# A change to a kernel

A Trainium2 kernel in raw Bass. Each change is traced through the code before it is run; then its result is given, and at the end why.

## The kernel

This version passes the check below. Parts that the changes do not touch are left out, as marked.

~~~python
from contextlib import ExitStack
import concourse.bass as bass
from concourse import mybir
ALU = mybir.AluOpType
ACT = mybir.ActivationFunctionType
AX_X = mybir.AxisListType.X
F32 = mybir.dt.float32
R32 = mybir.dt.float32r
BF16 = mybir.dt.bfloat16
U32 = mybir.dt.uint32
I32 = mybir.dt.int32
P = 128
# ... lines 13 to 22 left out
def await_(engine, sem, count):
    if not isinstance(count, int) or count > 0:
        engine.wait_ge(sem, count)
# ... lines 26 to 36 left out
    m = rows * (q - 4)
    return (down[0][:, m:m + rows], down[1][:, m:m + rows],
            raw[:, 2, n * m:n * (m + rows)].rearrange("p (m n) -> p m n", n=n))
def chain(engine, sem, per_batch):
    at = [0, 0]
    def begin(batch):
        at[:] = [batch, 0]
    def mark(ins):
        at[1] += 1
        ins.then_inc(sem, 1)
    def link(ins):
        mark(ins)
        engine.wait_ge(sem, at[0] * per_batch + at[1])
# ... lines 50 to 56 stand in the diff
    NT = S // P
    NC = C // P
    HT = H // NC
    E = t["rw"].shape[0]
    NPAIR = len(PART_PAIRS)
    ROW_MASK = NPAIR * D
    ROWS_S = ROW_MASK + 1
    ROWS_ST = ROWS_S + 2
    GROUPS, GH = H // 4, 4
    HH = H // 2
    GB = 4
    GT = GB * NT
    WHOLE, HALVES = routed_chunks(B * S, E, S)
    CHUNKS = WHOLE + HALVES
    STRIDE = region_rows(B * S, S)
    part_scr = nc.dram_tensor("part_scr", (2, 3, NC, P, S), BF16, kind="Internal").ap()
    mask_scr = nc.dram_tensor("mask_scr", (2, S), BF16, kind="Internal").ap()
    neg_scr = nc.dram_tensor("neg_scr", (2, 2 * HH, S), BF16, kind="Internal").ap()
    with ExitStack() as ctx:
# ... lines 76 to 79 left out
        def sem(name):
            return ctx.enter_context(nc.semaphore(name))
# ... lines 82 to 99 left out
        xhl = plan["high"][:]
# ... lines 101 to 124 left out
        trib, ones = sb("trib", [P, P], BF16), sb("ones", [P, P], BF16)
        chunk_at_i, chunk_at = sb("chunk_at_i", [P, CHUNKS], I32), sb("chunk_at", [P, 3, CHUNKS])
        free = x_sb[:].rearrange("p t c -> p (t c)")
        after = free[:, 0:CHUNKS * (E - 1)].rearrange("p (r e) -> p r e", e=E - 1)
        chunk_f = free[:, 2 * C:2 * C + 6 * CHUNKS].rearrange("p (a r) -> p a r", r=CHUNKS)
        few = free[:, 4 * C - 4:4 * C]
        s_ps = [ps(f"s_ps{i}", [P, S]) for i in range(3)]
        st_ps = [ps(f"st_ps{i}", [P, S]) for i in range(2)]
        misc = [ps(f"misc{i}", [P, 512]) for i in range(2)]
        oT = ps("oT", [P, 512])
        (w_in, rows_in, consts, consts_dve, w_cut, rw_ps, rw_cut, setup_sem, bcol_ps, bcol_ok, pads, x_in,
         a_ready, sq_done, s1_ready, mk_ready, xt_ps, xh_done, xl_done, xn_stored, cleared,
         qk_ps, qf_ready, r1_done, b1_done, b2_done, v_ps, v_out, vaug_done, mk_ps, mk_out,
# ... lines 138 to 151 stand in the diff
                "scattered"))
        AUG_DMAS = 2 * NPAIR + 2
        s_units = []
        for half_ in range(2):
            for q in reversed(range(NT)):
                keys = P * (q + 1)
                heads = S // keys
                s_units += [(q, h, heads, keys) for h in range(HH * half_, HH * (half_ + 1), heads)]
        st_units = []
        for g in range(GROUPS):
            for j in range(NT):
                heads = S // (S - P * j)
                st_units += [(g, j, h, heads) for h in range(0, GH, heads)]
# ... lines 165 to 220 left out
        def _(sp):
            end_reg, first_reg = (ctx.enter_context(sp.register(n)) for n in ("end", "first"))
            wst = qf[:].rearrange("p a (c n) -> p a c n", c=NC)
            def load_x(b):
                sp.dma_start(x_sb[:], t["x"][b].rearrange("(t p) c -> p t c", p=P)).then_inc(x_in, 16)
            load_x(0)
# ... lines 227 to 235 left out
            def store_norm(b):
                await_(sp, normed, b + 1)
                sp.dma_start(xn_dram[b].rearrange("(t p) c -> p t c", p=P), xn[:]).then_inc(xn_stored, 16)
            def fetch(b):
                await_(sp, scattered[b % 2], 16 * 2 * NT * (b // 2))
                await_(sp, xn_stored, 16 * (b + 1))
                sp.dma_start(xrow[:, b % 2], xn_dram[b].rearrange("(t p) c -> p t c", p=P)).then_inc(row_in[b % 2], 16)
            def fill_ends(experts):
                await_(sp, table_ready, 1)
                for e in experts:
                    sp.reg_load(end_reg, carry_i[0:1, e:e + 1])
                    end = sp.snap(end_reg)
                    sp.dma_start(expert_rows[bass.ds(end, S), :].rearrange("(t p) c -> p t c", p=P), zeros[:].to_broadcast([P, NT, C])
                                 ).then_inc(filled, 16)
# ... lines 250 to 257 left out
            def load_early():
                await_(sp, b1_done, 2 * NC * B)
                await_(sp, b2_done, 2 * NC * B)
                await_(sp, table_ready, 1)
# ... lines 262 to 268 left out
            def load_early_rows():
                sp.reg_load(first_reg, plan["row"][0:1, 0:1])
                row = sp.snap(first_reg)
                sp.dma_start(plan["raw"][:, 3 * 4 * C:].rearrange("p (t c) -> p t c", c=C),
                             expert_rows[bass.ds(row, S), :].rearrange("(t p) c -> p t c", p=P)
# ... lines 274 to 296 left out
            def body(i, par, tail, attend, maxima, project, norm):
                if maxima:
                    await_(sp, st_scored, NU * i)
                    await_(sp, qk_written[1], 16 * 2 * (i + 2))
                    load_aug(i + 1, 1 - par, 1)
                if attend:
                    load_neg(i, par, 1)
                if i == B:
                    for k in range(2):
                        await_(sp, scattered[k], 16 * 2 * NT * (B // 2))
                    await_(sp, filled, 16 * E)
                    load_early_rows()
                if tail:
                    await_(sp, o_normed, GROUPS * i)
# ... lines 311 to 316 stand in the diff
                if project:
                    store_parts(i + 2, 0)
                    await_(sp, qk_written[0], 16 * 2 * (i + 3))
                    store_masks(i + 2)
                if project:
                    if attend:
                        await_(sp, st_scored, NU * i + NU2)
                    load_aug(i + 2, par, 0)
                    store_parts(i + 2, 1)
                for b in scattered_in(i)[2:]:
                    fetch(b)
                if i == B - 2:
                    load_early()
                    fill_ends(range(E // 2))
                if maxima:
                    load_neg(i + 1, 1 - par, 0)
                for b in scattered_in(i + 1)[:2]:
                    fetch(b)
                if i == B - 1:
# ... lines 336 to 341 stand in the diff
            gp = nc.gpsimd
            gp.memset(identf[:], 1.0).then_inc(consts, 1)
            gp.memset(cmaskf, 0.0).then_inc(consts, 1)
            gp.memset(half[:], 0.5).then_inc(consts, 1)
            gp.memset(one[:], 1.0).then_inc(consts, 1)
            for k, value in enumerate((1.0 / C, LN1_EPS, -1.0)):
                gp.memset(norm_consts[:, k], value).then_inc(consts, 1)
            await_(pool, consts, 7)
            gp.affine_select(out=identf[:], in_=identf[:], compare_op=ALU.is_equal, fill=0.0, base=0,
                             pattern=[[-1, P]], channel_multiplier=1).then_inc(consts, 1)
            gp.affine_select(out=cmaskf[:, 0], in_=cmaskf[:, 0], compare_op=ALU.is_ge, fill=MASKED, base=0,
                             pattern=[[-1, P]], channel_multiplier=1).then_inc(consts, 1)
            gp.affine_select(out=cmaskf[:, 1], in_=cmaskf[:, 1], compare_op=ALU.is_ge, fill=MASKED, base=0,
# ... lines 355 to 362 left out
            def scatter(b, tiles):
                await_(pool, routes_ready, b // GB + 1)
                await_(pool, row_in[b % 2], 16 * (b // 2 + 1))
                for n in tiles:
                    for k in range(2):
                        at = plan["slot"][:, k, NT * b + n:NT * b + n + 1]
                        gp.indirect_dma_start(expert_rows, bass.IndirectOffsetOnAxis(ap=at, axis=0), xrow[:, b % 2, n],
# ... lines 370 to 457 left out
            def body(i, par, tail, attend, maxima, project, norm):
# ... lines 459 to 467 left out
                if project:
# ... lines 469 to 474 left out
                if project:
# ... lines 476 to 479 left out
                if project:
# ... lines 481 to 485 left out
                if project:
# ... lines 487 to 502 left out
        def _(act):
            fn = nc.scalar.activation
            def exps(b, u):
                g, j, h, heads = st_units[u]
                w = S - P * j
                await_(act, st_scored, NU * b + u + 1)
                if u == first_unit[g, j]:
                    await_(act, pv_done, NPV * b + NT * g + j - 1)
                fn(pT[:, j % 2, h:h + heads, 0:w], unit_view(column_bank(b, u), heads, w), ACT.Exp).then_inc(exp_done, 1)
            def copy_out(b, g):
                await_(act, pv_done, NPV * b + NT * (g + 1))
                await_(act, o_ps, GROUPS * b + g - 1)
                fn(oTs[:, g % 2], oT[:], ACT.Copy).then_inc(ot_copied, 1)
            def copy_neg(b, tt):
                await_(act, neg_ps[tt], b + 1)
                await_(act, neg_stored[tt], 16 * b)
# ... lines 519 to 524 stand in the diff
                await_(act, bcol_ok, 1)
                await_(act, qk_ps, 2 * NC * b + k + 1)
                if k == 0:
                    await_(act, b2_done, 2 * NC * b)
                await_(act, qk_written[k // 2], 32 * b)
                scale = float(D) ** -0.5 if u < NC else 1.0
                fn(parts[:, 0, u], misc[K_BANK[k]][:], ACT.Relu, bias=bcol[:, u:u + 1], scale=scale)
                fn(qf[:, u], misc[K_BANK[k]][:], ACT.Relu, bias=bcol[:, u:u + 1], scale=scale).then_inc(qf_ready, 1)
            def second_part(b, k):
                await_(act, r1_done, 2 * NC * b + k + 1)
                u = TILE_ORDER[k]
                fn(parts[:, 1, u], r1[:, u], ACT.Copy).then_inc(b1_done, 1)
            def key_ones(k):
                await_(act, ones_ready, 1)
                rows_ = k_aug[k][ROW_MASK:P].rearrange("p h (a n) -> p (h a) n", n=P)
                fn(rows_, ones[ROW_MASK:P].rearrange("p (o n) -> p o n", o=1).to_broadcast([P - ROW_MASK, H * S // P, P]),
                   ACT.Copy).then_inc(pads, 1)
            key_ones(0)
# ... lines 543 to 549 stand in the diff
            def body(i, par, tail, attend, maxima, project, norm):
                for s in range(NU):
                    if attend:
                        exps(i, s)
                    if s == AT_COPY[3] and tail:
                        copy_out(i - 1, 3)
                    if s == AT_NEG_OUT[1] and attend:
                        copy_neg(i, 1)
                    if s == AT_RELU and maxima:
                        await_(act, v_out, NT * (i + 2))
                        await_(act, pv_done, NPV * i)
                        fn(v_aug[1 - par][:, :, :, 0:D], vtmp[:].rearrange("p t (h d) -> p t h d", h=H),
                           ACT.Relu).then_inc(vaug_done, 1)
                    if s in AT_X and project:
                        x_high(i + 2, AT_X.index(s))
                    if s in AT_K and project:
                        tile_out(i + 2, AT_K.index(s))
                    if s in AT_SECOND and project:
# ... lines 568 to 570 left out
                    if s == AT_MASK and project:
# ... lines 572 to 589 left out
        def _(dve):
# ... lines 591 to 716 left out
            def ln_masks(b, h):
                if h == 0:
                    await_(dve, normed, b + 1)
                row_sums(xn, h).then_inc(mask_part, 1)
            mask_begin, mask_mark, mask, mask_end = chain(dve, chain_mask, 3)
            def ln_masks_end(b):
                mask_begin(b)
                await_(dve, mask_sum, b + 1)
                mask(vec.tensor_scalar(msk[:], s[MASK_SUM], 0.0, None, ALU.not_equal))
                await_(dve, mk_ps, b)
                mask_mark(vec.tensor_scalar(mq[:, b], msk[:], 0.0, INFINITE, ALU.is_equal, ALU.mult))
                mask_mark(vec.tensor_scalar(mk[:, 0], msk[:], 1.0, None, ALU.mult))
                vec.tensor_scalar(mk[:, 1], msk[:], 1.0, -MASKED, ALU.subtract, ALU.mult).then_inc(mk_ready, 1)
# ... lines 730 to 735 stand in the diff
                await_(dve, v_ps, NT * b + q + 1)
                if q == 0:
                    await_(dve, vaug_done, b)
                bank = misc[V_BANK[q]]
                vec.tensor_tensor(vtmp[:, q], bank[:, 0:C], bv_b[:], ALU.add)
                vec.tensor_tensor(logits[:, b, q], bank[:, C:C + E], rbias_b[:], ALU.add).then_inc(v_out, 1)
            def row_maximum(b, u):
                q, h, heads, keys = s_units[u]
                await_(dve, s_scored, NU * b + u + 1)
                vec.tensor_reduce(mx[:, q, h:h + heads], unit_view(s_ps[(NU * b + u) % 3], heads, keys), AX_X, ALU.max
                                  ).then_inc(s_max, 2)
            def minus_maxima(b, tt):
                m = mx[:, :, HH * tt:HH * (tt + 1)]
# ... lines 749 to 765 left out
            route_begin, _, route, route_end = chain(dve, chain_route, 16)
# ... lines 767 to 788 left out
            def second_pick(g):
                route(vec.tensor_tensor(pick[:, 1], across(countdown[:]), each(first_of[:, 1]), ALU.is_equal))
                vec.tensor_tensor(bothb[:, 0:GT], pick[:, 0], pick[:, 1], ALU.add).then_inc(both_ready, 1)
            def group_ranks(g):
                await_(dve, ranks_ready, g + 1)
                counts = misc[0][:, 0:(GT + 1) * E].rearrange("p (t e) -> p t e", e=E)
                route(vec.tensor_tensor(both[:], counts[:, 0:GT], across(carry[:]), ALU.add))
                vec.tensor_tensor(carry[:], counts[:, GT], carry[:], ALU.add).then_inc(ranks_read, 1)
                await_(dve, ranks_read, g + 1)
            def group_slots(g, a):
# ... lines 799 to 802 left out
                vec.tensor_copy(plan["slot"][:, :, GT * g:GT * (g + 1)], plan["slot_f"][:, :, GT * g:GT * (g + 1)]
                                ).then_inc(routes_ready, 1)
# ... lines 805 to 822 left out
            _, table_mark, table, _ = chain(dve, chain_table, 0)
# ... lines 824 to 863 left out
            def table_lookup(at, kind, skip, dst):
                shape = [P, CHUNKS, E - 1]
                ends, skip = (r[:, 0:E - 1].rearrange("p (o e) -> p o e", o=1).to_broadcast(shape)
                              for r in (ends_at[:, kind], skip))
# ... lines 868 to 883 left out
            def table_chunks():
# ... lines 885 to 892 left out
                vec.tensor_copy(plan["row"][:], chunk_f[:, 1]).then_inc(table_ready, 1)
            def body(i, par, tail, attend, maxima, project, norm):
                for s in range(NU):
# ... lines 896 to 902 left out
                    if project:
                        if i == -2 and s == 0:
                            for c in range(NC):
                                x_low(i + 2, c)
                        if i > -2 and s in AT_X_LOW:
                            x_low(i + 2, AT_X_LOW.index(s))
# ... lines 909 to 916 left out
                    if group_at(i) is not None:
                        if project:
# ... lines 919 to 967 left out
        def _(pe):
# ... lines 969 to 982 left out
            def transposes(b, c):
                for i in range(NT):
                    last = tp(misc[1 - c][:, P * i:P * (i + 1)], xn[:, i, P * c:P * (c + 1)], identf[:])
                last.then_inc(xt_ps, 1)
            def project_tile(b, k):
                u = TILE_ORDER[k]
                for c in range(NC):
                    last = three(misc[K_BANK[k]][:], [w[:, c, u] for w in wqk], [xhl[:, a, c] for a in range(2)],
                                 c == 0, c == NC - 1)
                last.then_inc(qk_ps, 1)
            def values(b, q):
                for c in range(NC):
                    last = three(misc[V_BANK[q]][:, 0:C + E], [xhl[:, a, c, P * q:P * (q + 1)] for a in range(2)],
# ... lines 996 to 1050 left out
            def ranks(g):
                await_(pe, both_ready, g + 1)
# ... lines 1053 to 1058 left out
                last.then_inc(ranks_ready, 1)
            def body(i, par, tail, attend, maxima, project, norm):
                for s in range(NU):
# ... lines 1062 to 1068 left out
                    if s == AT_ROWS[3] and tail:
                        await_(pe, v_out, NT * (min(i + 2, B) if isinstance(i, int) else i + 2))
                        await_(pe, o_normed, GROUPS * i - 2)
                        if group_at(i - 1) is not None:
                            await_(pe, ranks_read, group_at(i - 1) + 1)
                        output_rows(i - 1, 3)
                    if project:
# ... lines 1076 to 1086 left out
                        if s == AT_K[0]:
                            await_(pe, xl_done, NC * (b + 1))
# ... lines 1089 to 1101 left out
                    if s == AT_ROWS[0] and attend:
                        if project:
                            await_(pe, qf_ready, 2 * NC * b + 3)
                        await_(pe, o_normed, GROUPS * i)
                        if group_at(i) is not None and not project:
                            await_(pe, ranks_read, group_at(i) + 1)
                        output_rows(i, 0)
                    if s == AT_NEG[0] and maxima:
                        if project:
# ... lines 1111 to 1113 left out
                    if project:
# ... lines 1115 to 1122 left out
                    if s == AT_ROWS[1] and attend:
                        if project:
# ... lines 1125 to 1127 left out
                    if project:
# ... lines 1129 to 1135 left out
                    if s == AT_ROWS[2] and attend:
                        if project:
# ... lines 1138 to 1142 left out
                    if group_at(i) is not None and project and s == AT_RANK:
                        await_(pe, v_out, NT * (b + 1))
                        await_(pe, o_normed, GROUPS * i + 2)
                        ranks(group_at(i))
                    if group_at(i) is not None and not project and s == AT_RANK_LAST:
                        await_(pe, o_normed, GROUPS * i)
                        ranks(group_at(i))
                    if maxima:
                        row_scores(i + 1, 1 - par, s)
                    if tail and s < 2:
                        weigh(i - 1, 1 - par, GROUPS - 1, NT - 2 + s)
                    if attend:
                        column_scores(i, par, s)
                        for g in range(GROUPS):
                            for j in range(NT):
# ... lines 1158 to 1164 stand in the diff
    TILES = B * NT
    WHOLE, HALVES = routed_chunks(B * S, E, S)
    CHUNKS = WHOLE + HALVES
    STEPS = CHUNKS + B
    assert CHUNKS % 2 == 1 and WHOLE == 2 * B and HALVES >= 2
    ACC, GOT = 4, 3
    expert_results = nc.dram_tensor("expert_results", (WHOLE * S + HALVES * S // 2, C), F32, kind="Internal").ap()
    with ExitStack() as ctx:
        def sb(name, shape, dt=F32):
            return ctx.enter_context(nc.sbuf_tensor(name, shape, dt))
        def ps(name, shape, dt=F32):
            return ctx.enter_context(nc.psum_tensor(name, shape, dt))
        def sem(name):
            return ctx.enter_context(nc.semaphore("f_" + name))
# ... lines 1179 to 1183 left out
        w_dn = [early[2], [sb(f"w_dn_{s}", [P, NH, C], R32)[:] for s in "hl"]]
        xr = plan["raw"][:, 3 * NC * HID:].rearrange("p (t c) -> p t c", c=C)
        xc = [sb(f"xc{i}", [P, 2, NC, S], R32) for i in range(2)]
        hid = [[sb(f"hid_{s}{i}", [P, NH, S], R32) for s in "hl"] for i in range(2)]
        sil, hf = sb("sil", [P, 2, S]), sb("hf", [P, 2, S])
        yo = sb("yo", [P, NT, C])
        rows = sb("rows", [P, 4, NT, C])
        ident = sb("ident", [P, P])
        gamma_b, beta_b, fixed = sb("gamma_b", [P, C]), sb("beta_b", [P, C]), sb("fixed", [P, 5, NT])
        junk, vs = sb("junk", [P, NT, C], BF16), sb("vs", [P, NT])
        sm2 = sb("sm2", [P, 9, NT])
        gate = sb("gate", [P, 5, TILES])
        place_f, passed = sb("place_f", [P, 2, TILES]), sb("passed", [P, 2, TILES])
        place = sb("place", [P, 2, TILES], U32)
        gu = [ps(f"gu{i}", [P, 2, 512]) for i in range(2)]
        yp = ps("yp", [P, NT, C])
        xt = ps("xt", [P, NC, S])
# ... lines 1201 to 1206 stand in the diff
        (xt_ps, xh_done, xl_done, gu_ready, silu_done, h_done, hh_done, hl_done, y_ready, y_out,
         y_stored, stored, gate_chain, exp_ready, consts, final_chain, final_done, params_in, norm_in, res_in,
         sum_ready, res_ready, row_sums, mean_ready, centred, vs_done, out_chain, y_scaled, norm_read,
         norm_stored, placed) = [sem(n) for n in (
             "xt_ps xh_done xl_done gu_ready silu_done h_done hh_done hl_done y_ready y_out "
             "y_stored stored gate_chain exp_ready consts final_chain final_done params_in norm_in res_in "
             "sum_ready res_ready row_sums mean_ready centred vs_done out_chain y_scaled norm_read "
             "norm_stored placed").split()]
        def known(v):
            return isinstance(v, int)
        def width(n):
            return S // 2 if known(n) and WHOLE <= n < CHUNKS else S
        def piece(q, par):
            return weight_piece(q, w_raw[par], w_up[par], w_dn[par])
        def routed(engine, step):
# ... lines 1222 to 1226 left out
            for r in range(WHOLE, CHUNKS):
                step(r, r % 2, None, B if r < WHOLE + 2 else None)
        def shared(step):
            for c in range(B):
                step(CHUNKS + c, (CHUNKS + c) % 2, c)
        block = ctx.enter_context(nc.Block())
        @block.sync
        def _(sp):
            expert_reg = ctx.enter_context(sp.register("expert"))
            row_reg = ctx.enter_context(sp.register("row"))
            def load_w(k, par, w1, w3, w2):
                if not known(k) or k >= 2:
                    sp.wait_ge(w_low, (k - 1) * PIECES)
                for a, (w, parts) in enumerate(((w1, NC), (w3, NC), (w2, NH))):
                    sp.dma_start(w_raw[par][:, a].rearrange("p (c n) -> p c n", c=parts),
                                 w.rearrange("(c p) n -> p c n", p=P)).then_inc(w_in[par], 16)
            def load_shared(k):
                load_w(k, k % 2, t["sw1"][0], t["sw3"][0], t["sw2"][0])
            def load_routed(k, par):
                sp.reg_load(expert_reg, plan["expert"][0:1, bass.ds(k, 1)])
                e = sp.snap(expert_reg)
                load_w(k, par, *(t[n].rearrange("e c n -> (e c) n")[bass.ds(e * t[n].shape[1], t[n].shape[1]), :]
                                 for n in ("w1", "w3", "w2")))
            def chunk_rows(r):
                sp.reg_load(row_reg, plan["row"][0:1, bass.ds(r, 1)])
                row = sp.snap(row_reg)
                return expert_rows[bass.ds(row, width(r)), :]
            def load_x(n, src):
# ... lines 1255 to 1260 stand in the diff
                    sp.wait_ge(stored, 16 * (c - ACC + 1))
                sp.dma_start(acc[:, c % ACC], part_dram[c].rearrange("(t p) c -> p t c", p=P)
                             ).then_inc(acc_in[c % ACC], 16)
            def load_norm(pair):
                sp.wait_ge(norm_read, pair)
                for dst, src in ((out_y, part_dram), (out_sum, xn_dram)):
                    sp.dma_start(dst, src[pair - 1].rearrange("(t p) c -> p t c", p=P)).then_inc(norm_in, 16)
            def load_residual(pair):
                sp.dma_start(out_res, t["x"][pair - 1].rearrange("(t p) c -> p t c", p=P)).then_inc(res_in, 16)
            def store_norm(pair):
                sp.wait_ge(norm_read, pair + 1)
                sp.dma_start(part_dram[pair - 1].rearrange("(t p) c -> p t c", p=P), out_whole
                             ).then_inc(norm_stored, 16)
            def store_result(r):
                sp.wait_ge(y_out, r + 1)
                first = WHOLE * S + (r - WHOLE) * S // 2 if width(r) < S else r * S
                sp.dma_start(expert_results[bass.ds(first, width(r)), :].rearrange("(t p) c -> p t c", p=P),
                             yo[:, 0:width(r) // P]).then_inc(y_stored, 16)
            def store_out(c):
                sp.wait_ge(final_done, c + 1)
                sp.dma_start(out[c].rearrange("(t p) c -> p t c", p=P), acc[:, c % ACC]).then_inc(stored, 16)
            def store_half(h):
                sp.wait_ge(final_done, B + h)
                t_ = slice(NT // 2 * h, NT // 2 * (h + 1))
                sp.dma_start(out[B - 1].rearrange("(t p) c -> p t c", p=P)[:, t_], acc[:, (B - 1) % ACC, t_]
                             ).then_inc(stored, 16)
            def routed_step(r, par, begins, ends):
# ... lines 1288 to 1296 stand in the diff
                if par == 0 and begins is not None:
                    load_norm(begins)
                if known(r) and r == CHUNKS - 2:
                    load_shared(CHUNKS)
                elif not early and (not known(r) or r < CHUNKS - 2):
                    load_routed(r + 2, par)
                if par == 0 and begins is not None:
                    load_residual(begins)
                if par == 1 and ends is not None:
                    store_norm(ends)
            def shared_step(n, par, c):
                if c == 0:
# ... lines 1309 to 1316 stand in the diff
                    load_acc(c + 2)
            sp.sem_inc(norm_read, 1)
            sp.sem_inc(norm_stored, 16)
            load_x(1, chunk_rows(1))
            load_routed(1, 1)
            for dst, src in ((gamma_b, t["gamma"]), (beta_b, t["beta"])):
                sp.dma_start(dst[:], src.rearrange("(a n) -> a n", a=1).to_broadcast([P, C])).then_inc(params_in, 16)
            routed(sp, routed_step)
            shared(shared_step)
            store_out(B - 2)
            for h in range(2):
                store_half(h)
            sp.wait_ge(stored, 16 * (B + 1))
        @block.gpsimd
        def _(pool):
# ... lines 1332 to 1351 left out
            def gathers():
                for j in range(2 * NT):
                    pool.wait_ge(h_done, NH * CHUNKS + NH - 1 + j // 2)
                    gather(j // NT, j % NT)
                for c in range(2, B):
                    for i in range(NT):
                        pool.wait_ge(h_done, NH * (CHUNKS + c) + 1 + i)
# ... lines 1359 to 1402 left out
            pool.wait_ge(y_stored, 16 * CHUNKS)
            gathers()
        @block.scalar
        def _(act):
            fn = nc.scalar.activation
            def cut_high(k, half, pieces):
                for q in pieces:
                    high, _, raw = piece(q, half)
                    if q == 0:
                        act.wait_ge(w_in[half], 24 * (k - half) + 48)
                    fn(high, raw, ACT.Copy).then_inc(w_high, 1)
            def tile(n, par, m):
                act.wait_ge(gu_ready, NH * n + m + 1)
                w = width(n)
                fn(sil[:, m % 2, 0:w], gu[m % 2][:, 0, 0:w], ACT.Silu).then_inc(silu_done, 1)
# ... lines 1418 to 1424 stand in the diff
                tile(r, par, 0)
                x_high(r + 1, 1 - par)
                cut_high(r + 1, 1 - par, (0, 1))
                if par == 0 and ends is not None:
                    norm_scale(ends)
                if par == 1 and begins is not None:
                    norm_squares(begins)
                if not known(r) or r:
                    copy_result(r - 1)
                tile(r, par, 1)
                cut_high(r + 1, 1 - par, (2, 3))
                tile(r, par, 2)
                if not known(r) or r:
                    act.wait_ge(y_ready, r)
                cut_high(r + 1, 1 - par, (4, 5))
# ... lines 1440 to 1447 stand in the diff
                    tile(n, par, m)
            def norm_squares(pair):
                act.wait_ge(row_sums, pair)
                fn(outs[1], outs[0], ACT.Copy, scale=-1.0 / C).then_inc(mean_ready, 1)
                act.wait_ge(mean_ready, pair)
                for i in range(NT):
                    last = fn(junk[:, i], out_sum[:, i], ACT.Square, bias=sm2[:, 1, i:i + 1],
                              accum_out=vs[:, i:i + 1])
                last.then_inc(vs_done, 1)
            def copy_result(r):
                act.wait_ge(y_ready, r + 1)
                if not known(r) or r:
                    act.wait_ge(y_stored, 16 * r)
# ... lines 1461 to 1469 left out
            x_high(0, 0)
            routed(act, routed_step)
            shared(shared_step)
        @block.vector
        def _(dve):
            vec = nc.vector
            _, _, link, _ = chain(dve, gate_chain, 0)
            def tile(n, par, m):
                if not known(n) or NH * n + m >= 2:
                    dve.wait_ge(hl_done, NH * n + (m - 1))
                dve.wait_ge(silu_done, NH * n + m + 1)
                w = width(n)
                vec.tensor_tensor(hf[:, m % 2, 0:w], sil[:, m % 2, 0:w], gu[m % 2][:, 1, 0:w], ALU.mult
                                  ).then_inc(h_done, 1)
                dve.wait_ge(hh_done, NH * n + m + 1)
# ... lines 1485 to 1491 stand in the diff
                                      ALU.subtract).then_inc(xl_done, 1)
            def add_shared(c):
                dve.wait_ge(y_ready, CHUNKS + c + 1)
                dve.wait_ge(acc_in[c % ACC], 16 * (c // ACC + 1))
                at = acc[:, c % ACC]
                vec.tensor_tensor(at, yp[:], at, ALU.add).then_inc(y_out, 1)
            def norm_centre(pair):
                dve.wait_ge(params_in, 32)
                dve.wait_ge(sum_ready, pair)
                vec.tensor_reduce(outs[0], out_sum, AX_X, ALU.add).then_inc(row_sums, 1)
                dve.wait_ge(mean_ready, pair)
                for i in range(NT):
                    last = vec.scalar_tensor_tensor(out_y[:, i], out_sum[:, i], sm2[:, 1, i:i + 1], gamma_b[:],
# ... lines 1505 to 1519 left out
            def routed_step(r, par, begins, ends):
                tile(r, par, 0)
                x_low(r + 1, 1 - par)
                if known(r) and r == 2:
# ... lines 1524 to 1526 left out
                for m in range(1, NH):
                    tile(r, par, m)
            def complete(c, k):
                if k == 0:
                    dve.wait_ge(gathered[c % GOT], 16 * 2 * NT * (c // GOT + 1))
                    if c < B - 1:
                        dve.wait_ge(y_out, CHUNKS + c + 1)
                    else:
                        dve.wait_ge(acc_in[c % ACC], 16 * (c // ACC + 1))
                else:
                    dve.wait_ge(final_chain, c + 1)
                for i in range(NT):
                    at = acc[:, c % ACC, i]
                    last = vec.scalar_tensor_tensor(at, got[:, c % GOT, k, i],
                                                    gate[:, 3 + k, NT * c + i:NT * c + i + 1], at,
                                                    ALU.mult, ALU.add)
                last.then_inc(final_done if k and c < B - 1 else final_chain, 1)
            def add_half(h):
                dve.wait_ge(final_chain, B + 1)
                dve.wait_ge(y_ready, STEPS + h)
                t_ = slice(NT // 2 * h, NT // 2 * (h + 1))
                at = acc[:, (B - 1) % ACC, t_]
# ... lines 1549 to 1556 stand in the diff
                if c:
                    add_shared(c - 1)
                if c == B - 1:
                    complete(B - 2, 0)
                for m in range(1, NH):
                    tile(n, par, m)
            link(vec.tensor_tensor(gate[:, 0], plan["best"][:, 1], plan["best"][:, 0], ALU.subtract))
            dve.wait_ge(exp_ready, 1)
            link(vec.tensor_scalar(gate[:, 2], gate[:, 1], 1.0, None, ALU.add))
            link(vec.reciprocal(gate[:, 3], gate[:, 2]))
            link(vec.tensor_tensor(gate[:, 4], gate[:, 1], gate[:, 3], ALU.mult))
            x_low(0, 0)
            region_places()
            routed(dve, routed_step)
            shared(shared_step)
            complete(B - 2, 1)
            for k in range(2):
                complete(B - 1, k)
            for h in range(2):
                add_half(h)
        @block.tensor
        def _(pe):
# ... lines 1579 to 1584 stand in the diff
                for c in range(NC):
                    for i in range(width(n) // P):
                        last = tp(xt[:, c, P * i:P * (i + 1)], xr[:, i, P * c:P * (c + 1)], ident[:])
                    last.then_inc(xt_ps, 1)
            def up(n, m, par, wpar):
                if not known(n) or NH * n + m >= 2:
                    pe.wait_ge(h_done, NH * n + (m - 1))
                for a in range(2):
                    k = 0
                    for c in range(NC):
                        for x, y in PRODUCTS:
                            last = mm(gu[m % 2][:, a, 0:width(n)], w_up[wpar][x][:, a, c, P * m:P * (m + 1)],
                                      xc[par][:, y, c, 0:width(n)], start=k == 0, stop=k == 3 * NC - 1)
                            k += 1
                last.then_inc(gu_ready, 1)
            def down(n, par, wpar):
                pe.wait_ge(hl_done, NH * (n + 1))
                if not known(n) or n:
                    pe.wait_ge(y_out, n)
                for i in range(width(n) // P):
                    j = 0
                    for m in range(NH):
                        for x, y in PRODUCTS:
                            last = mm(yp[:, i], hid[par][x][:, m, P * i:P * (i + 1)], w_dn[wpar][y][:, m],
                                      start=j == 0, stop=j == 3 * NH - 1)
                            j += 1
                    if known(n) and n == STEPS - 1 and i == NT // 2 - 1:
                        last.then_inc(y_ready, 1)
                last.then_inc(y_ready, 1)
            def routed_step(r, par, begins, ends):
                pe.wait_ge(w_low, PIECES * r + 4)
                pe.wait_ge(xl_done, NC * (r + 1))
                up(r, 0, par, par)
                transposes(r + 1)
                if not known(r) or r:
                    pe.wait_ge(w_low, PIECES * r)
                    down(r - 1, 1 - par, 1 - par)
                for m in range(1, NH):
                    up(r, m, par, par)
# ... lines 1624 to 1633 stand in the diff
                for m in range(1, NH):
                    up(n, m, par, wpar)
            pe.wait_ge(consts, 7)
            transposes(0)
            routed(pe, routed_step)
            shared(shared_step)
            down(STEPS - 1, (STEPS - 1) % 2, CHUNKS % 2)
def program(nc, t, out):
    B, S, C = t["x"].shape
# ... lines 1643 to 1648 stand in the diff
    with (nc.sbuf_tensor("slot", [P, 2, B * NT], U32) as slot, nc.sbuf_tensor("best", [P, 2, B * NT], F32) as best,
          nc.sbuf_tensor("chunk_expert", [P, chunks], I32) as chunk_expert,
          nc.sbuf_tensor("slot_f", [P, 2, B * NT], F32) as slot_f, nc.sbuf_tensor("turns", [P, 4, E], F32) as turns,
          nc.sbuf_tensor("chunk_row", [P, chunks], I32) as chunk_row,
          nc.sbuf_tensor("early_raw", [P, 4 * 4 * C], F32) as early_raw,
          nc.sbuf_tensor("early_high", [P, 2, C // P, S], R32) as early_high,
          nc.sbuf_tensor("early_low", [P, 2, C // P, 2 * C], R32) as early_low,
          nc.sbuf_tensor("early_down", [P, 2, NT * C], R32) as early_down,
          nc.semaphore("early_w_in") as w_in, nc.semaphore("early_w_high") as w_high,
          nc.semaphore("early_w_low") as w_low, nc.semaphore("early_x_in") as x_in):
# ... lines 1659 to 1666 stand in the diff
        "w2": "L0_ffn_w2", "sw1": "L0_ffn_sw1", "sw3": "L0_ffn_sw3", "sw2": "L0_ffn_sw2"}
def kernel(**inputs):
    import numpy as _np
    import concourse.bacc as _bacc
    from concourse import mybir as _mybir
    from concourse.bass_utils import run_bass_kernel_spmd as _run
    nc = _bacc.Bacc("TRN2", target_bir_lowering=False, num_devices=1)
    arrays, args = {}, {}
    for short, name in _INS.items():
        a = _np.ascontiguousarray(inputs[name])
        arrays[f"in_{name}_dram"] = a
        args[short] = nc.dram_tensor(f"in_{name}_dram", a.shape, _mybir.dt.from_np(a.dtype), kind="ExternalInput").ap()
    out = nc.dram_tensor("out_0_dram", args["x"].shape, F32, kind="ExternalOutput").ap()
# ... lines 1680 to 1682 left out
~~~

## The check

Each version is built for the chip and then run in the instruction-level simulator with its race detector on. The run must end, and the outputs must be finite and agree with the reference within bounds. A version can fail by a data race, a semaphore race, a deadlock, NaN or inf, wrong values, a read of memory that it has not written, or a refusal by the build. The simulator fills memory that was never written with NaN and refuses most reads of bytes that still belong to an earlier tile. The race detector takes semaphore waits and drains, with what follows from them, as order. Queue order serves between TensorE's matmuls and transposes, except in the row-tile case below; on another engine it does not order a compute instruction's write after an earlier compute instruction's read, whatever the distance. It also counts as data races, when nothing orders them, two engines on one PSUM bank and 32-partition quadrant, reads included; two matmuls from different row tiles of one tiling mode into one bank and quadrant; and two Pool instructions in which different Q7 cores both read or both write the same 16 partitions, the cores being counted from each operand's start partition. A wait on an engine's compute instruction covers its earlier compute instructions. Most reads of SBUF or PSUM bytes last written under another tensor's name are refused, padding included.

## Change 1, to the kernel above

~~~diff
--- before.py
+++ after.py
@@ -50,7 +50,7 @@
     def end():
         assert at[1] == per_batch, tuple(at)
     return begin, mark, link, end
-def attention_phase(nc, t, part_dram, xn_dram, expert_rows, plan):
+def attention_phase(nc, t, part_dram, xn_dram, parts_dram, expert_rows, plan):
     B, S, C = t["x"].shape
     H = 16
     D = C // H
@@ -138,14 +138,14 @@
          mk_stored, s_scored, s_max, st_scored, exp_done, pv_done, ot_copied, o_ps, o_normed,
          y_stored, chain_ln, chain_small, chain_mask, mean_part, mean_ready, var_part, r0_ready, d1_ready, r1_ready, root_ready,
          rd_ready, mask_part, mask_sum, ones_ready, chain_rest, chain_neg, chain_norm, chain_quot, q_ready, normed,
-         both_ready, ranks_ready, ranks_read, routes_ready, table_ready, chain_route, chain_table, filled) = [sem(n) for n in (
+         both_ready, ranks_ready, ranks_read, routes_ready, table_ready, chain_route, chain_table, filled, xhl_stored) = [sem(n) for n in (
              "w_in rows_in consts consts_dve w_cut rw_ps rw_cut setup_sem bcol_ps bcol_ok pads x_in a_ready "
              "sq_done s1_ready mk_ready xt_ps xh_done xl_done xn_stored cleared qk_ps "
              "qf_ready r1_done b1_done b2_done v_ps v_out vaug_done mk_ps mk_out mk_stored s_scored s_max "
              "st_scored exp_done pv_done ot_copied o_ps o_normed y_stored chain_ln chain_small chain_mask mean_part mean_ready var_part r0_ready d1_ready r1_ready root_ready "
              "rd_ready mask_part mask_sum ones_ready chain_rest chain_neg chain_norm chain_quot "
              "q_ready normed both_ready ranks_ready ranks_read routes_ready table_ready chain_route chain_table "
-             "filled").split()]
+             "filled xhl_stored").split()]
         qk_written, aug_loaded, nm_ready, neg_ps, neg_out, neg_stored, neg_loaded, row_in, scattered = (
             [sem(f"{n}{i}") for i in range(2)] for n in (
                 "qk_written", "aug_loaded", "nm_ready", "neg_ps", "neg_out", "neg_stored", "neg_loaded", "row_in",
@@ -311,6 +311,9 @@
                     sp.dma_start(part_dram[i - 1].rearrange("(t p) c -> p t c", p=P), y[:]).then_inc(y_stored, 16)
                 if project:
                     store_norm(i + 2)
+                if project:
+                    await_(sp, xl_done, NC * (i + 3))
+                    sp.dma_start(parts_dram[i + 2], xhl[:].bitcast(F32)).then_inc(xhl_stored, 16)
                 if norm and (not isinstance(i, int) or i + 4 < B):
                     await_(sp, a_ready, i + 4)
                     load_x(i + 4)
@@ -336,6 +339,7 @@
                     fill_ends(range(E // 2, E))
             iterations(sp, body)
             await_(sp, xn_stored, 16 * B)
+            await_(sp, xhl_stored, 16 * B)
             await_(sp, y_stored, 16 * B)
         @block.gpsimd
         def _(pool):
@@ -519,6 +523,7 @@
                 fn(negT[:, tt], misc[1][0:2 * HH, 0:S // 2].bitcast(BF16), ACT.Copy).then_inc(neg_out[tt], 1)
             def x_high(b, c):
                 await_(act, xt_ps, NC * b + c + 1)
+                await_(act, xhl_stored, 16 * b)
                 fn(xhl[:, 0, c], misc[1 - c][:], ACT.Copy).then_inc(xh_done, 1)
             def tile_out(b, k):
                 u = TILE_ORDER[k]
@@ -543,7 +548,7 @@
             def early_high(q):
                 high, _, raw = weight_piece(q, *early_weights(plan, C))
                 await_(act, v_ps, NT * B)
-                await_(act, xl_done, NC * B)
+                await_(act, xhl_stored, 16 * B)
                 await_(act, qk_ps, 2 * NC * B)
                 await_(act, plan["w_in"], 48)
                 fn(high, raw, ACT.Copy).then_inc(plan["w_high"], 1)
@@ -730,6 +735,7 @@
                 mask_end()
             def x_low(b, c):
                 await_(dve, xh_done, NC * b + c + 1)
+                await_(dve, xhl_stored, 16 * b)
                 vec.tensor_tensor(xhl[:, 1, c], misc[1 - c][:], xhl[:, 0, c].bitcast(F32), ALU.subtract
                                   ).then_inc(xl_done, 1)
             def values_out(b, q):
@@ -1158,7 +1164,7 @@
                                 if last_unit[g, j] + 2 == s:
                                     weigh(i, par, g, j)
             iterations(pe, body)
-def ffn_phase(nc, t, part_dram, xn_dram, expert_rows, plan, out):
+def ffn_phase(nc, t, part_dram, xn_dram, parts_dram, expert_rows, plan, out):
     B, S, C = t["x"].shape
     E, _, HID = t["w1"].shape
     NT, NC, NH = S // P, C // P, HID // P
@@ -1201,6 +1207,7 @@
         outs = [sm2[:, k] for k in range(9)]
         out_y, out_sum, out_res, out_whole = (rows[:, k] for k in range(4))
         w_in = [plan["w_in"], sem("w_in")]
+        parts_in = sem("parts_in")
         w_high, w_low, xr_in = plan["w_high"], plan["w_low"], plan["x_in"]
         acc_in = [sem(f"acc_in{i}") for i in range(ACC)]
         gathered = [sem(f"gathered{i}") for i in range(GOT)]
@@ -1255,6 +1262,10 @@
                 if not known(n) or n:
                     sp.wait_ge(xt_ps, NC * n)
                 sp.dma_start(xr[:, 0:width(n) // P], src.rearrange("(t p) c -> p t c", p=P)).then_inc(xr_in, 16)
+            def load_parts(c):
+                n = CHUNKS + c
+                sp.wait_ge(gu_ready, NH * (n - 1))
+                sp.dma_start(xc[n % 2][:].bitcast(F32), parts_dram[c]).then_inc(parts_in, 16)
             def load_acc(c):
                 sp.wait_ge(norm_stored, 16 * (c + 2))
                 if c >= ACC:
@@ -1288,9 +1299,9 @@
                 early = width(r) < S and r < CHUNKS - 2
                 if early:
                     load_routed(r + 2, par)
-                if known(r) and r >= CHUNKS - 2:
-                    load_x(r + 2, xn_dram[r + 2 - CHUNKS])
-                else:
+                if known(r) and r == CHUNKS - 1:
+                    load_parts(0)
+                if not known(r) or r < CHUNKS - 2:
                     load_x(r + 2, chunk_rows(r + 2))
                 if not known(r) or r:
                     store_result(r - 1)
@@ -1309,8 +1320,8 @@
                     store_result(CHUNKS - 1)
                     load_acc(0)
                     load_acc(1)
-                if c < B - 2:
-                    load_x(n + 2, xn_dram[c + 2])
+                if c < B - 1:
+                    load_parts(c + 1)
                 if c >= 2:
                     store_out(c - 2)
                 if c < B - 2:
@@ -1418,7 +1429,7 @@
                 act.wait_ge(h_done, NH * n + m + 1)
                 fn(hid[par][0][:, m, 0:w], hf[:, m % 2, 0:w], ACT.Copy).then_inc(hh_done, 1)
             def x_high(n, par):
-                for c in range(NC):
+                for c in range(0 if known(n) and n == CHUNKS else NC):
                     act.wait_ge(xt_ps, NC * n + c + 1)
                     fn(xc[par][:, 0, c, 0:width(n)], xt[:, c, 0:width(n)], ACT.Copy).then_inc(xh_done, 1)
             def routed_step(r, par, begins, ends):
@@ -1440,8 +1451,6 @@
                 tile(r, par, 3)
             def shared_step(n, par, c):
                 tile(n, par, 0)
-                if c < B - 1:
-                    x_high(n + 1, 1 - par)
                 if c == 0:
                     copy_result(CHUNKS - 1)
                 for m in range(1, NH):
@@ -1485,7 +1494,7 @@
                 vec.tensor_tensor(hid[par][1][:, m, 0:w], hf[:, m % 2, 0:w], hid[par][0][:, m, 0:w].bitcast(F32),
                                   ALU.subtract).then_inc(hl_done, 1)
             def x_low(n, par):
-                for c in range(NC):
+                for c in range(0 if known(n) and n == CHUNKS else NC):
                     dve.wait_ge(xh_done, NC * n + c + 1)
                     w = width(n)
                     vec.tensor_tensor(xc[par][:, 1, c, 0:w], xt[:, c, 0:w], xc[par][:, 0, c, 0:w].bitcast(F32),
@@ -1549,8 +1558,6 @@
                 vec.tensor_tensor(at, yp[:, t_], at, ALU.add).then_inc(final_done, 1)
             def shared_step(n, par, c):
                 tile(n, par, 0)
-                if c < B - 1:
-                    x_low(n + 1, 1 - par)
                 if c >= 2:
                     for k in range(2):
                         complete(c - 2, k)
@@ -1579,6 +1586,8 @@
             mm, tp = nc.tensor.matmul, nc.tensor.transpose
             PRODUCTS = ((0, 0), (0, 1), (1, 0))
             def transposes(n):
+                if known(n) and n == CHUNKS:
+                    return
                 pe.wait_ge(xr_in, 16 * (n + 1))
                 if not known(n) or n:
                     pe.wait_ge(xl_done, NC * n)
@@ -1624,10 +1633,8 @@
             def shared_step(n, par, c):
                 wpar = CHUNKS % 2
                 pe.wait_ge(w_low, PIECES * CHUNKS + 4)
-                pe.wait_ge(xl_done, NC * (n + 1))
+                pe.wait_ge(parts_in, 16 * (c + 1))
                 up(n, 0, par, wpar)
-                if c < B - 1:
-                    transposes(n + 1)
                 if c < 2:
                     pe.wait_ge(w_low, PIECES * (CHUNKS + c))
                 down(n - 1, 1 - par, wpar if c else 1 - wpar)
@@ -1643,6 +1650,7 @@
     E, NT = t["rw"].shape[0], S // P
     part_dram = nc.dram_tensor("attention_sum", (B, S, C), F32, kind="Internal").ap()
     xn_dram = nc.dram_tensor("layernorm_rows", (B, S, C), F32, kind="Internal").ap()
+    parts_dram = nc.dram_tensor("layernorm_parts", (B, P, 2, C // P, S), F32, kind="Internal").ap()
     rows = E * region_rows(B * S, S)
     expert_rows = nc.dram_tensor("expert_rows", (rows, C), F32, kind="Internal").ap()
     chunks = sum(routed_chunks(B * S, E, S))
@@ -1659,8 +1667,8 @@
         plan = {"slot": slot, "best": best, "expert": chunk_expert, "row": chunk_row, "slot_f": slot_f,
                 "turns": turns, "raw": early_raw, "high": early_high, "low": early_low, "down": early_down,
                 "w_in": w_in, "w_high": w_high, "w_low": w_low, "x_in": x_in}
-        attention_phase(nc, t, part_dram, xn_dram, expert_rows, plan)
-        ffn_phase(nc, t, part_dram, xn_dram, expert_rows, plan, out)
+        attention_phase(nc, t, part_dram, xn_dram, parts_dram, expert_rows, plan)
+        ffn_phase(nc, t, part_dram, xn_dram, parts_dram, expert_rows, plan, out)
 _INS = {"x": "L0_attn_x", "wq": "L0_attn_Wq", "bq": "L0_attn_bq", "wk": "L0_attn_Wk", "bk": "L0_attn_bk",
         "wv": "L0_attn_Wv", "bv": "L0_attn_bv", "gamma": "L0_attn_gamma", "beta": "L0_attn_beta",
         "rw": "L0_ffn_router_w", "rb": "L0_ffn_experts_bias", "w1": "L0_ffn_w1", "w3": "L0_ffn_w3",
~~~

### Trace

1. Hunks in order.
 - `attention_phase` gains the argument `parts_dram`.
 - Semaphore `xhl_stored` is added to both name lists, last in each.
 - SP `body` stores `xhl` to `parts_dram[i + 2]` after `xl_done`.
 - SP's tail waits for `xhl_stored` at 16·B.
 - ACT `x_high` gains a wait on `xhl_stored`.
 - ACT `early_high` swaps an `xl_done` wait for `xhl_stored`.
 - DVE `x_low` gains a wait on `xhl_stored`.
 - `ffn_phase` gains the argument, and semaphore `parts_in` is created.
 - `load_parts(c)` writes `xc[n % 2]`.
 - `routed_step` on SP drops the last two `load_x` calls and calls `load_parts(0)` at r = CHUNKS-1.
 - `shared_step` on SP calls `load_parts(c + 1)` for c < B-1.
 - ACT and DVE skip `x_high`/`x_low` for n = CHUNKS and lose their shared-step calls.
 - PE `transposes` returns for n = CHUNKS, and its shared-step call goes.
 - PE's shared step waits for `parts_in` instead of `xl_done`.
 - `program` allocates `parts_dram` and passes it.

2. Shapes of the store and load. `early_high` is `[P, 2, C // P, S]` R32, `parts_dram[b]` is `[P, 2, C // P, S]` F32, and `xc` is `[P, 2, NC, S]` R32. With `.bitcast(F32)` on the SBUF side both DMAs are F32 to F32, so neither casts. That matters because the Trainium skill (DMA page) allows a cast only from GpSimd and counts any float32r destination as one. Whether the builder objects to float32r matmul operands filled by a DMA through an F32 view, the Trainium skill does not say; no printed line refuses it.

3. Can `xhl` be overwritten while the store reads it? For batch b the store is issued after `await_(sp, xl_done, NC * (i + 3))`, which is NC·(b+1). The next writers, `x_high(b+1, c)` and `x_low(b+1, c)`, wait for `xhl_stored` at 16·(b+1). Trips: b=0 waits for 0 and is skipped; b=1 waits for 16; b=B-1 waits for 16·(B-1). `early_high`, which reuses these bytes, waits for 16·B, and that implies `xl_done` at NC·B. Reads by PE beside a DMA read are harmless. The overwrite hazard is closed by the new waits.

4. Can two stores be in flight on `xhl_stored`? Store b+1 needs `xl_done` at NC·(b+2), which needs `x_low(b+1, ·)`, which has waited for 16·(b+1). So store b has landed before store b+1 is issued; every wait value has one meaning.

5. Does SP stall for ever at the new `xl_done` wait? It stands after `store_norm(i + 2)` and before `load_x(i + 4)`, `store_parts` and `load_aug(i + 2, ...)`. `x_low(i+2)` needs `xh_done`, then `xt_ps`, then `xn` of batch i+2, already normed for `store_norm`. The later SP work serves the projections of i+2, which follow `xl_done`, or later norms. At i=-2 DVE runs `x_low` at s=0. Some slot constants are left out, so slot positions are not checked; no printed line forms a cycle.

6. DRAM order between phases: SP's tail waits for `xhl_stored` at 16·B, all B stores, before the attention block ends. Every slab is therefore written before `load_parts` reads it.

7. Removed transposes. For n = CHUNKS, `transposes`, `x_high` and `x_low` all skip, and the shared-step calls for n > CHUNKS are gone. The last `load_x` is for CHUNKS-1, issued at r = CHUNKS-3, since `r < CHUNKS - 2`. The last wait for `xl_done` is NC·CHUNKS at most, from routed r = CHUNKS-1, and x_low(0..CHUNKS-1) supplies exactly that. `xr_in` and `xt_ps` stay consistent.

8. Is `xc[n % 2]` free when `load_parts` writes it? It waits for `gu_ready` at NH·(n-1), so every `up` through n-2 is complete. For n = CHUNKS (odd) the buffer is `xc[1]`, last read by up(CHUNKS-2). For n = CHUNKS+1 it is `xc[0]`, last read by up(CHUNKS-1). ACT's and DVE's writes came before those matmuls through `xl_done`. The data overlap is closed.

9. Does that wait block SP? At shared c it needs up(CHUNKS+c-1) complete. DVE's tiles there may need `add_shared(c-2)`, whose `load_acc(c-2)` was issued at shared step c-4 or, for the first two, at c=0. PE needs `parts_in` 16·c, from a load issued earlier. No cycle appears.

10. Can two `load_parts` be in flight on `parts_in`? It is one semaphore, and PE waits `pe.wait_ge(parts_in, 16 * (c + 1))`.
 - Load 0 is issued at r = CHUNKS-1. At shared c=0 SP first runs `store_result(CHUNKS - 1)`, which waits for `y_out` at CHUNKS. That comes from `copy_result(CHUNKS-1)`, after down(CHUNKS-1), which PE issues after its wait for `parts_in` 16. So load 0 has landed before load 1 is issued.
 - Load 1 (n = CHUNKS+1) is issued at c=0. Next on SP is `load_acc(2)`, waiting only for `norm_stored`.
 - At c=1 SP reaches `load_parts(2)`, n = CHUNKS+2, which waits for `gu_ready` at NH·(CHUNKS+1): up(CHUNKS) complete. up(CHUNKS) waited for `parts_in` 16 only, that is, load 0. The wait for 32 precedes up(CHUNKS+1, 0), which this `gu_ready` value does not cover.
 So nothing makes load 1 land before load 2 is issued.

11. Is that harmless because both DMAs sit on SP's queue? The Trainium skill (DMA page) says a DMA's 16 engines finish independently, that completion is not FIFO per issuing engine, and that two DMAs in flight on one semaphore can let a wait pass before the earlier has landed. Starting from 16, load 1 and load 2 can each contribute part of the next 16, so `parts_in >= 32` can be met with part of `xc[0]` still unwritten. The same holds between loads 2 and 3: up(CHUNKS+1) gates load 3 and proves only load 1; SP's `store_out(0)` comes after load 3. For loads 2 and 3 alike, load c+1's `gu_ready` wait covers up(CHUNKS+c-1), which proves load c-1 and not load c.

12. Does the trip exist? `load_parts(2)` needs B ≥ 3; `GB = 4` groups batches by four, so it does. The neighbouring rings differ: `load_x` waits for `xt_ps` at NC·n, which proves the previous `xr_in` load, and `acc_in` has one semaphore for each of four buffers.

13. Weighing. The attention side is ordered and the phase boundary is closed. The fault present on every schedule is the unordered pair of increments on `parts_in`, first at the wait for 32. It would also leave up(CHUNKS+1) unordered with load 1's bytes, but the ambiguous wait is its form. The remaining doubt is the float32r operand filled by DMA. The forecast is a semaphore race on `parts_in`.

Verdict before the run: it fails with a semaphore race (chance of passing: 14 in 100).

### Result

The version failed with a semaphore race.

~~~text
SemaphoreRace: PE (I-22669) waits for semaphore $193 f_parts_in >= 32, which can be met by SP (I-18585) (incremented it to 32) and also by SP (I-18589) (incremented it to 48): on hardware the wait may pass after either.
~~~

## Trying a fix

Steps 10 and 11 found it. The wait is PE's `pe.wait_ge(parts_in, 16 * (c + 1))` at c = 1; SP (I-18585) is load 1, which brings `f_parts_in` to 32, and SP (I-18589) is load 2, which brings it to 48. A repair must make each load land before the next is issued.

~~~diff
--- before.py
+++ after.py
@@ -1266,4 +1266,6 @@
                 n = CHUNKS + c
                 sp.wait_ge(gu_ready, NH * (n - 1))
+                if c:
+                    sp.wait_ge(parts_in, 16 * c)
                 sp.dma_start(xc[n % 2][:].bitcast(F32), parts_dram[c]).then_inc(parts_in, 16)
             def load_acc(c):
~~~

Load c now follows the full count of load c-1, so load 2's increment is ordered after the one that PE's wait for 32 counts; later pairs follow alike. The new wait needs only DMAs that SP has already issued, so it adds no cycle, and no semaphore or space is added. What remains is a fault hidden behind the first, in left-out slots or in the float32r operands filled by DMA. That risk seems moderate. Chance of passing: 84 in 100.

The patched version passed the check.

The run confirms that the extra wait orders the increments on `parts_in` as the check requires; no chip ran it. The patch cures the fault but gives up the overlap of two loads into different `xc` buffers, and holds SP meanwhile. "A repair must make each load land before the next is issued" is too strong: one semaphore per buffer, as in `acc_in`, would also serve. No other printed place needs the same mend.

## Why change 1 failed

An increment that a wait did not count is safe when it is ordered after the wait, or after the increments that the wait counted. Load 2's increments are ordered after neither, since its `gu_ready` wait covers only up(CHUNKS), which waited for load 0. The Trainium skill's DMA page warns of stale bytes when two DMAs in flight share one semaphore. On a chip PE could read an unfinished `xc[0]`; that was not run. Before the change PE waited on `xl_done`, which DVE's compute instructions raise.

The trace in hindsight. The forecast was right, by the real cause; steps 10 and 11 decided it, and they hold. Step 5 is false in one sentence: the SP work after the new wait does not serve only the projections of i+2 or later norms, since `fetch(b)` and `load_neg(i + 1, 1 - par, 0)` also come after it; its finding that SP does not stall stands. Step 12 inferred B ≥ 3 from `GB = 4`, a guess, as B is not printed; the increment to 48 shows a third load. Step 5 left slot positions unchecked because constants are left out. The patched version keeps the store, the `xhl_stored` waits and the F32 view of `xc`, so it settles the doubts about SP stalling and about float32r operands filled by DMA, as far as the check goes; it was not run on a chip.

To carry over. When DMA loads into alternating buffers share one semaphore, check that what comes before each load, such as the wait that frees its buffer, also proves that the previous load on that semaphore has landed; if it does not, wait for the previous load before issuing the next, or give each buffer its own semaphore.
